# A change to a kernel

A Trainium2 kernel in raw Bass. Each change is traced through the code before it is run; then its result is given, and at the end why.

## The inputs

From the reference program:

~~~python
kernel_name = 'mk_macaron_d4_jaxref_r8_278f67'
~~~

The reference program's inputs, by name, type and shape:

~~~text
L0_attn_x: float32 [1, 2048, 128]
L0_attn_Wq: float32 [128, 1024]
L0_attn_Wk: float32 [128, 256]
L0_attn_Wv: float32 [128, 256]
L0_attn_Wconv: float32 [1536, 4]
L0_attn_Wa: float32 [128, 16]
L0_attn_Walpha: float32 [128, 16]
L0_attn_Wb: float32 [128, 4]
L0_attn_A_log: float32 [16]
L0_attn_dt_bias: float32 [16]
L0_attn_norm_w: float32 [64]
L0_attn_Wo: float32 [1024, 128]
L0_ffn_router_w: float32 [8, 128]
L0_ffn_router_b: float32 [8]
L0_ffn_expert_w: float32 [8, 128, 128]
L0_ffn_expert_b: float32 [8, 128]
L1_attn_W_in: float32 [128, 384]
L1_attn_b_in: float32 [384]
L1_attn_W_out: float32 [128, 128]
L1_attn_b_out: float32 [128]
L1_ffn_rw1: float32 [128, 128]
L1_ffn_rb1: float32 [128]
L1_ffn_rw2: float32 [128, 8]
L1_ffn_rb2: float32 [8]
L1_ffn_we1: float32 [8, 128, 512]
L1_ffn_be1: float32 [8, 512]
L1_ffn_we2: float32 [8, 512, 128]
L1_ffn_be2: float32 [8, 128]
L2_attn_guidance_trajectories: float32 [64, 128]
L2_ffn_router_gate: float32 [8, 128]
L2_ffn_w_gate: float32 [8, 512, 128]
L2_ffn_router_up: float32 [8, 128]
L2_ffn_w_up: float32 [8, 512, 128]
L2_ffn_router_down: float32 [8, 512]
L2_ffn_w_down: float32 [8, 128, 512]
L3_attn_a: float32 [128]
L3_attn_b: float32 [128]
L3_attn_w_out: float32 [128, 128]
L3_attn_b_out: float32 [128]
L3_ffn_router_w: float32 [128, 16]
L3_ffn_wg_r: float32 [16, 128, 32]
L3_ffn_wu_r: float32 [16, 128, 32]
L3_ffn_wd_r: float32 [16, 32, 128]
L3_ffn_wg_s: float32 [2, 128, 64]
L3_ffn_wu_s: float32 [2, 128, 64]
L3_ffn_wd_s: float32 [2, 64, 128]
~~~

## The kernel

This version passes the check below. Parts that the changes do not touch are left out, as marked.

~~~python
import numpy as np
import concourse.bass as bass
from concourse import mybir
from contextlib import ExitStack
F32 = mybir.dt.float32
BF16 = mybir.dt.bfloat16
ACT = mybir.ActivationFunctionType
ALU = mybir.AluOpType
AX = mybir.AxisListType
P = 128
D = 128
T = 2048
TB = 512
NB = T // TB
TPB = TB // P
# ... lines 16 to 18 left out
ROUTERS = 2
EXPERTS = 8
SLOT_TILES = 2 * TPB + EXPERTS - 1
# ... lines 22 to 25 left out
        self.sem, self.start = sem, LEAD
    def at(self, n):
        return n + (self.start + 1)
class Later:
    def __init__(self, counter, by):
        self.counter, self.by, self.sem = counter, by, counter.sem
    def at(self, n):
        return self.counter.at(n + self.by)
# ... lines 34 to 46 left out
        self.bank = [psum[:, b * TB:(b + 1) * TB] for b in range(8)]
        self.two_banks = [psum[:, b * TB:(b + 2) * TB] for b in (0, 2, 4, 6)]
        self.row_pair = [psum[:, b * TB:(b + 2) * TB] for b in (0, 6)]
    def sbuf(self, name, shape, dtype=F32):
        return self.stack.enter_context(self.nc.sbuf_tensor(name, shape, dtype))
    def counter(self, name):
        return self.counters[name]
# ... lines 54 to 127 left out
    def dve_norm(self, dve, n, scale=None):
# ... lines 129 to 135 left out
class Route:
    def __init__(self, k, st, name, experts, routers, topk, denominator, rows, bias=None, later=0, bank=1, by_dma=False):
# ... lines 138 to 140 left out
        G = self.G = TPB * routers
# ... lines 142 to 264 left out
        turned = self.bank1[:, 0:TB // 2].bitcast(BF16)
# ... lines 266 to 283 left out
        self.turned, self.tokens_out = k.counter("tokens_turned"), k.counter("tokens_out")
# ... lines 285 to 506 left out
        at = (i * TPB + j) * ROUTERS + r
# ... lines 508 to 518 left out
class LinearDesk:
    def __init__(self, k, region):
        E, G, W = EXPERTS, TPB * ROUTERS, ROUTERS * EXPERTS
# ... lines 522 to 528 left out
        self.tiles, self.last, self.base = (t(n, [P, W]) for n in ("tiles", "last", "base"))
        self.slot, self.position = t("slot", [P, TPB, W]), t("position", [P, 2 * G])
# ... lines 531 to 545 left out
        self.tiles, self.last, self.base = (t(n, [P, E]) for n in ("tiles", "last", "base"))
        self.slot, self.position = t("slot", [P, TPB, E]), t("position", [P, 2 * TPB])
# ... lines 548 to 553 left out
        self.k, self.gather, self.mix, self.turn, self.add, self.added, self.passed = k, gather, mix, turn, add, added, passed
# ... lines 555 to 592 left out
        self.scale = w["b"] if stage == "A3" else None
# ... lines 594 to 717 left out
def two_ahead(eng, main, steps, route_step, norm_step, begun=False, norm_after=None, route_after=None, between=None):
# ... lines 719 to 761 left out
        spread, scale, used = (k.counter(x) for x in ("spread", "scaled", "expert_used"))
        y_ready, x_done = k.counter("y_ready"), k.counter("x_done")
# ... lines 764 to 904 left out
            def add_to_x(n):
                dve.wait_ge(y_ready.sem, y_ready.at(n))
                xb = k.x[:, bass.ts(n, TB)]
                dve.scalar_tensor_tensor(xb, bank_y[n % 2], 0.5, xb, ALU.mult, ALU.add).then_inc(x_done.sem, 1)
# ... lines 909 to 919 left out
def sorted_silu_ffn(k, w, loads=(), begun=None, follows=None, leave=False):
    nc, C = k.nc, 4
    TILES, RING, LAST, AHEAD = SLOT_TILES, 6, NB * SLOT_TILES - 1, 2
# ... lines 923 to 928 left out
        turned = st("turned", [P, TILES, P])
# ... lines 930 to 941 left out
        y_ready, y_out = k.counter("y_ready"), k.counter("y_out")
        y_kept = [k.counter(f"y_kept_{g}") for g in range(4)]
        y_here, y_mixed, y_turned, x_done = (k.counter(x) for x in ("y_here", "y_mixed", "y_turned", "y_added"))
# ... lines 945 to 949 left out
        def dma(counter, n):
            return counter.start + 16 * n
# ... lines 952 to 971 left out
        def add_to_x(dve, n, bank):
            xb = k.x[:, bass.ts(n, TB)]
            dve.wait_ge(y_turned.sem, y_turned.at(n))
            dve.scalar_tensor_tensor(xb, bank[:, :], 0.5, xb, ALU.mult, ALU.add).then_inc(x_done.sem, 1)
# ... lines 976 to 1293 left out
        for counter in counters:
# ... lines 1295 to 1304 left out
        last = NB - 1
# ... lines 1306 to 1309 left out
def sorted_linear_ffn(k, w, loads=(), begun=None, follows=None, left=None):
    nc, C, HALVES, RING = k.nc, 4, 2 * TPB, 6
    TILES = ROUTERS * SLOT_TILES
# ... lines 1313 to 1315 left out
    with ExitStack() as s:
# ... lines 1317 to 1319 left out
        turned = st("turned", [P, 2, 4, P])
# ... lines 1321 to 1332 left out
        down_made, down_used, y_turned, x_done = (k.counter(x) for x in ("lin_down_made", "lin_down_used", "lin_y_turned", "x_done"))
# ... lines 1334 to 1336 left out
        def dma(counter, n):
            return counter.start + 16 * n
# ... lines 1339 to 1611 left out
        def _(act):
# ... lines 1613 to 1623 left out
            def scale_gate(n, j):
                act.wait_ge(gathered[j % 2].sem, dma(gathered[j % 2], 4 * (2 * n + j // 2 + 1)))
                act.activation(back[:, j % 2, 0, :], back[:, j % 2, 0, :], ACT.Copy,
                               scale=d.share[:, n, 0, j * ROUTERS:j * ROUTERS + 1]).then_inc(scaled.sem, 1)
# ... lines 1628 to 1697 left out
        def _(dve):
# ... lines 1699 to 1711 left out
            def use_down(n, q):
# ... lines 1713 to 1717 left out
                for e in range(4):
# ... lines 1719 to 1721 left out
                    if half == 0 and e == 0:
                        last = dve.tensor_scalar(y[:, j, :], here, share, None, ALU.mult)
                    else:
                        last = dve.scalar_tensor_tensor(y[:, j, :], here, share, y[:, j, :], ALU.mult, ALU.add)
                last.then_inc(down_used.sem, 1)
            def add_to_x(n):
                xb = k.x[:, bass.ts(n, TB)]
                dve.wait_ge(y_turned.sem, y_turned.at(n))
                dve.scalar_tensor_tensor(xb, k.bank[0][:, :], 0.5, xb, ALU.mult, ALU.add).then_inc(x_done.sem, 1)
# ... lines 1731 to 1799 left out
    for counter in stored:
        counter.start += 16 * NB * TILES // RING
    for counter in gathered:
# ... lines 1803 to 1806 left out
def shared_routed_ffn(k, w, loads=(), begun=None, follows=None):
    nc, C = k.nc, 4
    C1 = C + 1
    with ExitStack() as s:
# ... lines 1811 to 1821 left out
        gate_scaled, used, x_done = k.counter("scaled"), k.counter("expert_used"), k.counter("x_done")
# ... lines 1823 to 1831 left out
        def routed(i, step, last=NB - 1):
# ... lines 1833 to 1936 left out
        def _(dve):
# ... lines 1938 to 1947 left out
            def add_to_x(n):
                dve.wait_ge(used.sem, used.at(n * C1 + C))
                xb = k.x[:, n * TB:(n + 1) * TB]
                dve.scalar_tensor_tensor(xb, bank_y[:, :], 0.5, xb, ALU.mult, ALU.add).then_inc(x_done.sem, 1)
# ... lines 1952 to 1975 left out
def scan_attention(k, w, follows):
    nc = k.nc
    with ExitStack() as s:
# ... lines 1979 to 1984 left out
        y_ready, x_done = k.counter("y_ready"), k.counter("x_done")
# ... lines 1986 to 1991 left out
        def _(pe):
            def project(n):
                pe.wait_ge(scanned.sem, scanned.at(n))
                pe.wait_ge(x_done.sem, x_done.at(n - 2))
                pe.matmul(k.bank[2 + n % 2 * 4][:, :], w["w_out"], y[:, n * TB + 1:(n + 1) * TB + 1],
                          start=True, stop=True).then_inc(y_ready.sem, 1)
# ... lines 1998 to 2028 left out
        def _(dve):
# ... lines 2030 to 2034 left out
            def add_to_x(n):
                dve.wait_ge(y_ready.sem, y_ready.at(n))
                xb = k.x[:, n * TB:(n + 1) * TB]
                dve.scalar_tensor_tensor(xb, k.bank[2 + n % 2 * 4][:, :], w["b_out"], xb, ALU.add,
                                         ALU.add).then_inc(x_done.sem, 1)
# ... lines 2040 to 2059 left out
def window_attention(k, w, follows=None):
    nc, G, NT = k.nc, 64, T // P
    V = P + G
    with ExitStack() as s:
# ... lines 2064 to 2089 left out
        def two_banks(b, at=0):
# ... lines 2091 to 2096 left out
        def _(pe):
# ... lines 2098 to 2103 left out
            def project(b):
                if b == 0:
                    pe.wait_ge(guide_ready.sem, guide_ready.at(0))
                pe.wait_ge(deviation.sem, deviation.at(b))
                for t in range(TPB):
                    mm = pe.matmul(two_banks(b)[:, t, P:V], k.x[:, tile(b, t) * P:(tile(b, t) + 1) * P], guide_turned[:, :],
                                   start=True, stop=True)
                mm.then_inc(projected.sem, 1)
# ... lines 2112 to 2185 left out
        def _(act):
# ... lines 2187 to 2203 left out
            def exponentials(b):
                for t in range(TPB):
                    i = tile(b, t)
                    last = act.activation(parts[:, i, P:V], parts[:, i, P:V], ACT.Exp, scale=along[:, i:i + 1],
                                          accum_out=total[:, i:i + 1])
                last.then_inc(exped.sem, 1)
            def mix(b):
                act.wait_ge(sum_ready.sem, sum_ready.at(b))
                for t in range(TPB):
                    i = tile(b, t)
                    last = act.activation(mixed[:, i, :], two_banks(b)[:, t, 0:V], ACT.Copy, scale=wsum[:, i:i + 1])
# ... lines 2215 to 2245 left out
        def _(dve):
# ... lines 2247 to 2258 left out
            def normalise(b):
# ... lines 2260 to 2263 left out
                for t in range(TPB):
                    i = tile(b, t)
                    last = dve.tensor_scalar(xn[:, i, :], two_banks(b)[:, t, 0:V], rstd[:, i:i + 1], None, ALU.mult)
# ... lines 2267 to 2270 left out
            def values(b):
# ... lines 2272 to 2279 left out
                for t in range(TPB):
                    i = tile(b, t)
                    last = dve.tensor_scalar(parts[:, i, P:V], parts[:, i, P:V], blend[:, i:i + 1], None, ALU.mult)
# ... lines 2283 to 2288 left out
            def add_to_x(b):
                dve.wait_ge(out_ready.sem, out_ready.at(b))
                xb = k.x[:, b * TB:(b + 1) * TB]
                dve.tensor_tensor(xb, k.bank[4][:, :], xb, ALU.add).then_inc(done.sem, 1)
# ... lines 2293 to 2336 left out
def softmax_attention(k, w, scratch, follows=None):
    nc = k.nc
    HEADS, HD, GH = 16, 8, 4
    GROUPS, KT, QB = HEADS // GH, T // P, NB
    STEPS = GROUPS * QB
    SCALE = HD ** -0.5
    TILES_OF = KT * GH
    PAIRS_OF = 2 * GH * TPB
    AHEAD = PAIRS_OF + 8
    M_ROW = 72
    OPERANDS, ROW_OPERANDS, STORES = 12, 24, 8
    FIRST_OPERANDS = 3 * NB + 9
    q_parts, k_parts, row_parts, inverse_rows = scratch
    with ExitStack() as s:
# ... lines 2351 to 2356 left out
        k_ops = st("k_ops", [P, 2, GH, T], BF16)
# ... lines 2358 to 2366 left out
        probs = k.probs[:, :].rearrange("p (b h t) -> p b h t", b=2, h=GH)
# ... lines 2368 to 2371 left out
        max_parts = low("max_parts", [P, P], BF16)
        max_rows = low("max_rows", [3 * GH * TPB, P], BF16)
        sums = low("sums", [P, 2, TB])
        inverse = low("inverse", [P, GH * TB // P])
        by_sum = low("by_sum", [P, TB])
        row_high.append(low("row_high_q", [P, TB], BF16))
        row_whole = [sums[:, 0, :], sums[:, 1, :]]
        names = ("qk_pre", "qk_out", "qk_split", "v_pre", "v_out", "v_ready",
# ... lines 2380 to 2389 stand in the diff
        def pair_at(m):
            i, hp = m // PAIRS_OF, m % 2
# ... lines 2392 to 2398 stand in the diff
                for qp in range(2):
                    for kp in range(2):
                        at = 32 * h + 16 * qp + 8 * kp
                        eng.dma_start(row_q[g % 2][at:at + 8, :], row_parts[qp, :, g * GH + h, :]).then_inc(rows_loaded[g % 2].sem, 16)
        with nc.Block() as block:
            @block.sync
            def _(sp):
# ... lines 2406 to 2417 left out
                def load_row_keys(g):
                    if g > 1:
                        sp.wait_ge(row_scores.sem, row_scores.at(PAIRS_OF * (g - 1) * QB - 1))
# ... lines 2421 to 2425 left out
                def load_operands(g, parts):
                    if g > 1:
                        sp.wait_ge(scores.sem, scores.at(TILES_OF * (g - 1) * QB - 1))
# ... lines 2429 to 2436 left out
                def load_first_keys(n):
                    sp.wait_ge(kept[n % 2].sem, dma(kept[n % 2], (n // 2 + 1) * STORES))
                    if n == 0:
                        sp.wait_ge(ones_made.sem, ones_made.at(0))
# ... lines 2441 to 2450 left out
                def put_max(i):
                    sp.wait_ge(max_out.sem, max_out.at(i))
                    if i > 0:
                        sp.wait_ge(max_loaded.sem, dma(max_loaded, i))
                    sp.dma_start(q_ops[M_ROW:M_ROW + 3, i // QB % 2, i % QB, :, :].rearrange("p h t -> p (h t)"),
                                 max_rows[:, :]).then_inc(max_loaded.sem, 16)
                def deal_sums(i):
                    sp.wait_ge(sums_out.sem, sums_out.at(i))
                    if i > 0:
                        sp.wait_ge(inverse_back.sem, dma(inverse_back, GH * i))
                    sp.dma_start(inverse[:, :], sums[HD:P:32, i % 2, :]).then_inc(sums_dealt.sem, 16)
                def spread_inverse(i):
                    sp.wait_ge(inverted.sem, inverted.at(i))
                    if i > 0:
                        sp.wait_ge(normalised.sem, normalised.at(i - 1))
                    sp.dma_start(inverse_rows.rearrange("h (a t) -> (h a) t", a=32), inverse[:, :]).then_inc(inverse_kept.sem, 16)
                    sp.wait_ge(inverse_kept.sem, dma(inverse_kept, i + 1))
# ... lines 2468 to 2473 stand in the diff
                    load_first_keys(n)
                    if n == 0:
                        load_first_queries(slice(0, 1), loaded[0])
                put_max(0)
                load_first_queries(slice(1, NB), queries_loaded)
                for i in range(STEPS):
                    g = i // QB + 1
# ... lines 2481 to 2486 stand in the diff
                        load_operands(g, (i % QB,))
                    if g < GROUPS and i % QB == 0:
                        load_row_keys(g)
                    if g < GROUPS and i % QB == 1:
                        load_row_queries(sp, g)
            @block.gpsimd
            def _(pool):
# ... lines 2494 to 2502 left out
                def split_max(i):
                    n = GH * TPB
                    pool.wait_ge(neg_made.sem, neg_made.at(i))
# ... lines 2506 to 2515 left out
                def values(g):
                    if g > 1:
                        pool.wait_ge(summed.sem, summed.at((g - 1) * QB * KT - 1))
                    bias = w["v_bias"][:, g * 32:(g + 1) * 32].rearrange("p (h d) -> p h d", d=HD)
                    for half in range(2):
                        at = slice(half * KT // 2, (half + 1) * KT // 2)
                        last = pool.tensor_tensor(v_group[g % 2][:, at, :, 0:HD],
# ... lines 2523 to 2558 left out
            def _(pe):
                def item(n, which):
                    at = 5 * n + which
                    if at > 3:
                        drained = (at - 4) // 5, (at - 4) % 5
                        if drained[1] < 2:
                            pe.wait_ge(row_out.sem, row_out.at(2 * drained[0] + drained[1]))
                        elif drained[1] < 4:
                            pe.wait_ge(out.sem, out.at(2 * drained[0] + drained[1] - 2))
                        else:
                            pe.wait_ge(v_out.sem, v_out.at(drained[0]))
                    if which == 0:
                        pe.wait_ge(norm.normed.sem, norm.normed.at(n))
                    into = k.bank[2 + at % 4]
                    tokens = xn[:, n * TB:(n + 1) * TB]
                    if which < 2:
                        pe.matmul(into[:, :], w["row_k" if which == 0 else "row_q"], tokens, start=True, stop=True).then_inc(row_pre.sem, 1)
                    elif which < 4:
                        pe.matmul(into[:, :], w["qk"][:, which - 2, :], tokens, start=True, stop=True).then_inc(pre.sem, 1)
                    else:
# ... lines 2579 to 2581 left out
                        mm.then_inc(v_pre.sem, 1)
                def row_pair(m):
                    i, hp, qt, kb = pair_at(m)
                    g = i // QB
                    if m == 0:
                        pe.wait_ge(norm.normed.sem, norm.normed.at(NB - 1))
                    if m < PAIRS_OF and m % 8 == 0:
                        pe.wait_ge(row_made.sem, row_made.at(max(2 * kb, 1)))
                    elif m == PAIRS_OF:
                        pe.wait_ge(row_made.sem, row_made.at(2 * NB - 1))
                    elif m % (PAIRS_OF * QB) == 0:
                        pe.wait_ge(rows_loaded[g % 2].sem, dma(rows_loaded[g % 2], ROW_OPERANDS * ((g + 1) // 2)))
                    if m > 1:
                        pe.wait_ge(row_max.sem, row_max.at(m - 2))
                    for h in (2 * hp, 2 * hp + 1):
                        rows = slice(32 * h, 32 * h + 32)
                        at = i % QB * TB + qt * P
# ... lines 2599 to 2611 stand in the diff
                        elif i == 1:
                            pe.wait_ge(queries_loaded.sem, dma(queries_loaded, 9))
# ... lines 2614 to 2621 stand in the diff
                    pe.wait_ge(expd.sem, expd.at(i * TILES_OF + (kt * GH + GH - 1)))
                    if kt == 0:
                        pe.wait_ge(sums_out.sem, sums_out.at(i - 1))
                        pe.wait_ge(v_ready.sem, v_ready.at(g))
                    for h in range(GH):
                        mm = pe.matmul(k.bank[5][32 * h:32 * h + 32, :], v_group[g % 2][:, kt, h, :],
                                       probs[:, kt % 2, h, :], start=(kt == 0), stop=(kt == KT - 1))
                    mm.then_inc(summed.sem, 1)
                def turn_last():
                    pe.wait_ge(sums_out.sem, sums_out.at(STEPS - 1))
                    for j in range(TPB):
                        mm = pe.transpose(k.bank[2][:, j * P:(j + 1) * P], sums[:, LAST, j * P:(j + 1) * P], k.ident[:, :])
                    mm.then_inc(max_turned.sem, 1)
                    pe.wait_ge(inverted.sem, inverted.at(STEPS - 1))
                    for j in range(TPB):
# ... lines 2637 to 2649 stand in the diff
                norm.pe_variance(pe, NB - 1)
                item(0, 2)
                item(0, 3)
                norm.pe_spread(pe, NB - 1)
                for at in range(4, 7):
                    item(at // 5, at % 5)
                for m in range(PAIRS_OF):
                    row_pair(m)
# ... lines 2658 to 2664 stand in the diff
                    row_pair(m)
                for i in range(STEPS):
                    for m in range(TILES_OF):
                        kt, h = m // GH, m % GH
# ... lines 2669 to 2681 stand in the diff
                        if h < GH - 1:
                            continue
                        if i == STEPS - 1 and ahead:
                            if kt == 0:
                                pe.wait_ge(row_max.sem, row_max.at(PAIRS_OF * STEPS - 1))
                            ahead.pe(pe, {0: "centre", 2: "variance", 4: "spread", 5: "hidden", 7: "logits", 8: "by_token",
                                          10: "turn"}.get(kt))
                            if kt == 0:
                                ahead.second.pe_centre(pe, 1)
                            elif kt == 2:
                                pe.wait_ge(ahead.norm.copied.sem, ahead.norm.copied.at(1))
                                ahead.second.pe_variance(pe, 1)
                            elif kt == 4:
# ... lines 2695 to 2713 stand in the diff
                    made = k.bank[2 + (5 * n + which) % 4]
                    if which < 2:
                        at = 2 * n + which
                        act.wait_ge(row_pre.sem, row_pre.at(at))
                        act.wait_ge(row_made.sem, row_made.at(at - 2))
                        bias = w["row_bias"][:, which:which + 1]
                        act.activation(row_whole[which], made[:, :], ACT.Identity, bias=bias)
                        act.activation(row_high[which][:, :], made[:, :], ACT.Identity, bias=bias).then_inc(row_out.sem, 1)
                    elif which < 4:
# ... lines 2723 to 2726 left out
                        if n > 1:
                            act.wait_ge(kept[n % 2].sem, dma(kept[n % 2], STORES * (n // 2)))
                        act.activation(parts[:, n % 2, j, 0, :], made[:, :], ACT.Identity,
                                       bias=w["qk_bias"][:, j:j + 1]).then_inc(out.sem, 1)
                    else:
                        act.wait_ge(v_pre.sem, v_pre.at(n))
                        act.activation(v_all[n // 2][:, n % 2 * TPB:(n % 2 + 1) * TPB, :].rearrange("p t c -> p (t c)"), made[:, :],
                                       ACT.Copy).then_inc(v_out.sem, 1)
                def max_rows_out(i):
# ... lines 2736 to 2752 stand in the diff
                    if at == 2:
                        norm.act_deviation(act, NB - 1)
                    item(at // 5, at % 5)
                max_rows_out(0)
                for i in range(STEPS):
                    for m in range(TILES_OF):
# ... lines 2759 to 2761 left out
                        if m == TURN_AT * GH + 3 and i + 1 < STEPS:
                            max_rows_out(i + 1)
                        if i == STEPS - 1 and ahead and m % GH == GH - 1:
# ... lines 2765 to 2772 left out
                act.wait_ge(max_turned.sem, max_turned.at(STEPS + 1))
                act.activation(sums[:, LAST, :], k.bank[3][:, :], ACT.Copy).then_inc(sums_out.sem, 1)
            @block.vector
            def _(dve):
                def row_operand(n, which):
                    rows, less = row_of[which]
                    dve.wait_ge(row_out.sem, row_out.at(2 * n + which))
                    dve.scalar_tensor_tensor(rows[:, n * TB:(n + 1) * TB], row_high[which][:, :], w["row_less"][:, less:less + 1],
                                             row_whole[which], ALU.mult, ALU.add).then_inc(row_made.sem, 1)
                def row_highest(m):
                    i, hp, qt, kb = pair_at(m)
                    dve.wait_ge(row_scores.sem, row_scores.at(m))
                    into = highest[:, i % 2, :, kb:kb + 1].rearrange("p (h q) o -> p h (q o)", q=TPB)[:, 2 * hp:2 * hp + 2, qt:qt + 1]
                    dve.tensor_reduce(into, k.row_pair[hp].rearrange("p (h t) -> p h t", h=2), AX.X, ALU.max).then_inc(row_max.sem, 1)
                    if m % PAIRS_OF == PAIRS_OF - 1:
                        dve.drain()
                        dve.wait_ge(max_split.sem, max_split.at(i - 1))
                        dve.tensor_reduce(neg_max[:, :], highest[:, i % 2, :, :], AX.X, ALU.max,
                                          negate=True).then_inc(neg_made.sem, 1)
                def invert(i):
                    dve.wait_ge(sums_dealt.sem, dma(sums_dealt, i + 1))
                    dve.reciprocal(inverse[:, :], inverse[:, :]).then_inc(inverted.sem, 1)
                def divide_last():
                    dve.wait_ge(max_turned.sem, max_turned.at(STEPS))
                    by_token = k.bank[2][:, :].rearrange("p (a m) -> p a m", m=32)
                    dve.reciprocal(inverse[:, :].unsqueeze(2), by_token[:, :, HD:HD + 1])
# ... lines 2799 to 2812 stand in the diff
                norm.dve_norm(dve, NB - 1)
                row_operand(1, 0)
                row_operand(1, 1)
# ... lines 2816 to 2820 left out
                for i in range(STEPS):
                    for kt in range(KT):
                        pair = AHEAD + PAIRS_OF * i + 2 * kt
                        if kt == 4 and i > 0:
                            invert(i - 1)
                        if pair < PAIRS_OF * STEPS:
                            row_highest(pair)
                        if i == STEPS - 1 and ahead:
                            ahead.dve(dve, {3: "invert", 4: "norm", 8: "choose", 10: "weigh", 11: "place"}.get(kt))
                            if kt == 3:
# ... lines 2831 to 2851 stand in the diff
def gated_kernel_attention(k, w, scratch, by_head, follows):
    gates = GateTables(k, w, by_head)
    tiles = ChunkTiles(k, scratch, by_head)
    project_and_convolve(k, w, scratch, gates, tiles)
    run_chunks(k, w, gates, tiles, follows)
class GateTables:
# ... lines 2858 to 2875 left out
    def wait_tiles(self, eng):
        for kept in self.kept:
            eng.wait_ge(kept.sem, kept.start + 16 * NB * 12 // 4)
# ... lines 2879 to 2894 left out
        act.activation(z, z, ACT.Exp, scale=-1.0)
        act.activation(tmp, tmp, ACT.Exp, scale=-1.0)
# ... lines 2897 to 2939 left out
class ChunkTiles:
    def __init__(self, k, scratch, by_head):
        G, R, HD, PAIRS = 4, 4, 64, 2
# ... lines 2943 to 2987 left out
def project_and_convolve(k, w, scratch, gates, tiles):
    nc = k.nc
    TILES, KTILE = 12, 8
# ... lines 2991 to 3003 left out
        k.counter(n) for n in ("gka_made", "gka_copied", "gka_haloed", "gka_convolved", "gka_taps_ready"))
    kept = [k.counter(f"gka_kept_{b}") for b in range(4)]
    silu, squared, z_made, z_out, sums_made, sums_out = (k.counter(n) for n in (
# ... lines 3007 to 3012 left out
    with nc.Block() as block:
# ... lines 3014 to 3058 left out
        def _(act):
            def copy(n, j):
# ... lines 3061 to 3067 left out
                act.activation(acc[:, s, :], banks[s][:, :], ACT.Copy,
                               scale=w["conv"][:, 4 * j + 3:4 * j + 4]).then_inc(copied.sem, 1)
# ... lines 3070 to 3127 left out
        def _(dve):
            def sums(n):
# ... lines 3130 to 3182 left out
def run_chunks(k, w, tables, tiles, follows):
    nc = k.nc
    G, R, HD, PAIRS = 4, 4, 64, 2
# ... lines 3186 to 3195 left out
     o_turned, oT_ready, y_ready, x_done) = (k.counter(n) for n in names)
# ... lines 3197 to 3199 left out
    def all_of(dma, c, n=1):
# ... lines 3201 to 3209 left out
    with ExitStack() as s:
# ... lines 3211 to 3235 left out
        def _(pe):
# ... lines 3237 to 3312 left out
            def project(c):
                pe.wait_ge(oT_ready.sem, oT_ready.at(c * 2 + 1))
                for i in range(8):
                    mm = pe.matmul(k.bank[7][:, 0:CH], w["out"][:, i, :], oT[:, i, :], start=(i == 0), stop=(i == 7))
                mm.then_inc(y_ready.sem, 1)
# ... lines 3318 to 3370 left out
        def _(act):
# ... lines 3372 to 3377 left out
            def o_copies(c, last=False):
                act.wait_ge(o_turned.sem, o_turned.at(c * 2 - 1))
                act.wait_ge(u_made.sem, u_made.at(c * 6 + 5))
                for half in (1, 0):
                    into = lambda t: t[:, :, :, half, :].rearrange("q p r f -> q (p r) f")
# ... lines 3383 to 3402 left out
            def oT_copies(c):
                act.wait_ge(y_ready.sem, y_ready.at(c - 1))
                for p in range(PAIRS):
                    act.wait_ge(o_turned.sem, o_turned.at(c * 2 + p))
                    act.activation(flat(oT[:, 4 * p:4 * p + 4, :]), k.bank[7 - p][:, :], ACT.Copy,
                                   scale=w["norm_w"]).then_inc(oT_ready.sem, 1)
# ... lines 3409 to 3484 left out
        def _(dve):
# ... lines 3486 to 3506 left out
            def keys_values(c, b, again=True):
# ... lines 3508 to 3512 left out
                for v, col in ((0, 20), (1, 16)):
                    for p in range(PAIRS):
                        last = dve.tensor_tensor(kv[b][:, p, v, :, :], cols[:, v, 2 * p:2 * p + 2, :],
# ... lines 3516 to 3540 left out
            def factor_of_o(c):
# ... lines 3542 to 3545 left out
                for p in range(PAIRS):
                    a = t["alpha"][:, :, 8 * p:8 * p + 8].rearrange("p c (h r) -> p r (c h)", h=2)
                    last = dve.tensor_tensor(o_var[:, p, :, :], o_var[:, p, :, :], a, ALU.mult)
                last.then_inc(factor_ready.sem, 1)
            def add_to_x(c):
                dve.wait_ge(y_ready.sem, y_ready.at(c))
                xb = k.x[:, bass.ts(c, CH)]
                dve.tensor_tensor(xb, k.bank[7][:, 0:CH], xb, ALU.add).then_inc(x_done.sem, 1)
# ... lines 3554 to 3603 left out
ROUTE_STEPS = ("logits", "logits_out", "by_token", "shifted", "exped", "weighed", "turned", "rows")
COUNTERS = (
    ["ln_centred", "ln_copied", "ln_squared", "ln_variance", "ln_deviation", "ln_inverted", "ln_spread", "ln_normed"]
    + [f"{r}_{x}" for r in ("route", "down_route", "wide_route") for x in ROUTE_STEPS]
    + ["rows_kept", "spread", "scaled", "expert_used", "y_ready", "x_done", "router_pre", "router_hidden",
       "hidden_pre", "hidden_done", "gate_ready", "up_ready", "gate_silu", "inter_ready", "scan_input", "scanned", "win_guide_size", "win_guide_unit", "win_guide_turned", "win_guide_ready",
# ... lines 3610 to 3616 stand in the diff
        "loaded", "steps_here", "since_here", "gates", "decay_made", "turned", "kv", "kd", "scores", "masked",
        "u", "x", "x_since", "x_used", "o_out", "state_decayed", "state_made", "state", "o_var", "o_sd", "o_factor",
        "o_scaled", "o_turned", "oT", "y", "x_done")]
)
EITHER = dict(zip(
    ["route_weighed", "route_turned", "route_rows"] + ["gka_" + x for x in (
        "made", "copied", "convolved", "silu", "k_squared", "haloed", "taps_ready", "z_made", "z_out", "loaded", "steps_here", "since_here",
        "gates", "decay_made", "turned", "kv", "kd", "scores", "masked", "u", "x", "x_since", "x_used")],
# ... lines 3625 to 3631 left out
EITHER.update(zip(["qk_pre", "qk_out", "qk_split", "v_pre", "v_out", "v_ready", "row_scores", "row_max", "max_split", "max_turned", "max_out",
# ... lines 3633 to 3646 left out
def pieces(**a):
# ... lines 3648 to 3661 left out
    out = {
        "const": {
            "centre": eye - f(1 / D), "mean": np.full((P, P), 1 / D, f), "ident": eye,
            "ln_eps": np.full((P, 1), LN_EPS, f),
            "before": np.triu(np.full((P, P), 1 / P, f), 1), "tile_no": np.tile(np.arange(16, dtype=f)[None], (P, 1)),
# ... lines 3667 to 3704 left out
        "A0": {
# ... lines 3706 to 3708 left out
            "out": t(a["L0_attn_Wo"][tile_features()].reshape(8, P, D), 1, 0, 2).reshape(P, -1),
# ... lines 3710 to 3714 left out
        "conv_rows": {
            "taps": np.tile(t(conv_by_tile(a["L0_attn_Wconv"])[2::3], 0, 2, 1).reshape(1, -1), (P, 1)),
        },
        "A1": {
            "qk": a["L1_attn_W_in"][:, 0:256],
            "qk_bias": a["L1_attn_b_in"][0:256].reshape(2, P).T,
            "row_k": np.repeat(a["L1_attn_W_in"][:, 128:160].reshape(D, 4, 1, 8), 4, 2).reshape(D, P),
            "row_q": np.repeat(a["L1_attn_W_in"][:, 0:32].reshape(D, 4, 1, 8), 4, 2).reshape(D, P),
            "row_bias": np.stack([np.repeat(a["L1_attn_b_in"][at:at + 32].reshape(4, 1, 8), 4, 1).reshape(P) for at in (128, 0)], 1),
# ... lines 3724 to 3731 stand in the diff
            "guide_rows": a["L2_attn_guidance_trajectories"],
            "step": eye - np.eye(P, k=1, dtype=f), "step_over": -np.eye(P, k=1 - P, dtype=f),
            "band": np.array([[band_weight(t - j) for t in range(P)] for j in range(P)], f),
# ... lines 3735 to 3740 left out
def tile_features():
    return np.concatenate([np.arange(64) + 64 * (8 * p + 4 * half + r)
                           for p in range(2) for r in range(4) for half in range(2)])
def conv_by_tile(w):
    return w[np.concatenate([tile_features(), np.arange(1024, 1536)])].reshape(12, P, 4)
def packed(group):
    where, at = {}, 0
# ... lines 3748 to 3768 left out
def build(nc, dram, where, x_in, x_out, stages=STAGES):
    with ExitStack() as stack:
# ... lines 3771 to 3794 left out
        k.big_mid = big[:, 16768:21504]
        k.probs = k.sbuf("probs", [P, 8 * TB])
        k.x = k.sbuf("x", [P, T])
        k.xn = k.sbuf("xn", [P, T])
        k.centre, k.mean, k.ident, k.ln_eps, k.before, k.tile_no = (
            piece("const", n) for n in ("centre", "mean", "ident", "ln_eps", "before", "tile_no"))
# ... lines 3801 to 3828 left out
        here, weights_here, x_here, select_here = (stack.enter_context(nc.semaphore(n)) for n in (
# ... lines 3830 to 3894 left out
        for i, (name, groups) in enumerate(stages):
            before, begun = begun, None
# ... lines 3897 to 3934 left out
~~~

## The check

Each version is built for the chip and then run in the instruction-level simulator with its race detector on. The run must end, and the outputs must be finite and agree with the reference within bounds. A version can fail by a data race, a semaphore race, a deadlock, NaN or inf, wrong values, a read of memory that it has not written, or a refusal by the build. The simulator fills memory that was never written with NaN and refuses most reads of bytes that still belong to an earlier tile.

## Change 1, to the kernel above

~~~diff
--- before.py
+++ after.py
@@ -2380,10 +2380,10 @@
                  "max_loaded", "row_scores", "row_max", "max_split", "max_turned", "max_out", "scores", "exponentials",
                  "summed", "sums_out", "sums_dealt", "sums_inverted", "inverse_back", "normalised", "y_ready", "x_done",
                  "ones_made", "inverse_kept",
-                 "neg_made", "row_pre", "row_out", "row_made", "queries_loaded")
+                 "neg_made", "row_pre", "row_out", "row_made", "queries_loaded", "sums_packed")
         (pre, out, split, v_pre, v_out, v_ready, max_loaded, row_scores, row_max, max_split,
          max_turned, max_out, scores, expd, summed, sums_out, sums_dealt, inverted, inverse_back, normalised, y_ready,
-         x_done, ones_made, inverse_kept, neg_made, row_pre, row_out, row_made, queries_loaded) = (k.counter(x) for x in names)
+         x_done, ones_made, inverse_kept, neg_made, row_pre, row_out, row_made, queries_loaded, packed) = (k.counter(x) for x in names)
         kept, loaded, rows_loaded = ([k.counter(f"{x}_{b}") for b in range(2)] for x in ("qk_kept", "operands_loaded", "rows_loaded"))
         def dma(counter, n):
             return n * 16 + counter.start
@@ -2392,7 +2392,24 @@
             return (i, hp, m // 2 % 4, m // 8) if i == 0 else (i, hp, m % PAIRS_OF // 8, m // 2 % 4)
         def last_pair_before(i, kt):
             return min(AHEAD + PAIRS_OF * i + 2 * kt, PAIRS_OF * STEPS) - 1
-        TURN_AT, PROJECT_AT, LAST = 13, 8, (STEPS - 1) % 2
+        TURN_AT, PROJECT_AT, LAST = 13, 10, (STEPS - 1) % 2
+        FIRST_PROJECTED = STEPS - QB
+        attn = k.big_mid[:, 0:T]
+        RING_OF = TILES_OF + 1
+        TURN_SLOT = GH * (TURN_AT + 1)
+        def ring_at(i, m):
+            return i * RING_OF + m + (1 if m >= TURN_SLOT and i + 1 < STEPS else 0)
+        def ring_bank(at):
+            return k.bank[2 + at % 3]
+        def wait_ring(eng, at):
+            before = at - 3
+            if before < 0:
+                return
+            i, slot = divmod(before, RING_OF)
+            if slot == TURN_SLOT and i + 1 < STEPS:
+                eng.wait_ge(max_out.sem, max_out.at(i + 1))
+            else:
+                eng.wait_ge(expd.sem, expd.at(i * TILES_OF + slot - (1 if slot > TURN_SLOT and i + 1 < STEPS else 0)))
         ahead = follows(k, Carve(k.big_low[:, 0:8 * TB]), later=0, banks=(1, 6), apart=6, token_bank=0, copied_later=NB) if follows else None
         def load_row_queries(eng, g):
             for h in range(GH):
@@ -2468,6 +2485,12 @@
                     for h in range(GH):
                         sp.dma_start(by_sum[32 * h:32 * h + HD, :],
                                      inverse_rows[h:h + 1, :].to_broadcast([HD, TB])).then_inc(inverse_back.sem, 16)
+                def pack_sums(i):
+                    g, qb = divmod(i, QB)
+                    sp.wait_ge(normalised.sem, normalised.at(i))
+                    for h in range(GH):
+                        at = HD * (g * GH + h)
+                        sp.dma_start(attn[at:at + HD, qb * TB:(qb + 1) * TB], sums[32 * h:32 * h + HD, i % 2, :]).then_inc(packed.sem, 16)
                 for n in range(NB):
                     for j in range(2):
                         store_parts(n, j)
@@ -2481,6 +2504,7 @@
                     if i > 0:
                         deal_sums(i - 1)
                         spread_inverse(i - 1)
+                        pack_sums(i - 1)
                     if i + 1 < STEPS:
                         put_max(i + 1)
                     if g < GROUPS and i % QB < 3:
@@ -2599,13 +2623,19 @@
                         mm = pe.matmul(k.row_pair[hp][:, (h % 2) * TB:(h % 2 + 1) * TB], row_q[g % 2][rows, at:at + P],
                                        row_k[g % 2][rows, kb * TB:(kb + 1) * TB], start=True, stop=True)
                     mm.then_inc(row_scores.sem, 1)
-                def turn_max(i, before):
+                def turn_max(i):
                     pe.wait_ge(max_split.sem, max_split.at(i))
-                    pe.wait_ge(row_max.sem, row_max.at(before))
-                    pe.transpose(k.bank[6][:, 0:P // 2].bitcast(BF16), max_parts[:, :],
+                    if i == 0:
+                        pe.wait_ge(row_max.sem, row_max.at(PAIRS_OF - 1))
+                        into = k.bank[6]
+                    else:
+                        at = (i - 1) * RING_OF + TURN_SLOT
+                        wait_ring(pe, at)
+                        into = ring_bank(at)
+                    pe.transpose(into[:, 0:P // 2].bitcast(BF16), max_parts[:, :],
                                  k.ident_bf[:, :]).then_inc(max_turned.sem, 1)
                 def score(i, m):
-                    g, kt, h, at = i // QB, m // GH, m % GH, i * TILES_OF
+                    g, kt, h = i // QB, m // GH, m % GH
                     if m == 0:
                         if i == 0:
                             pe.wait_ge(loaded[0].sem, dma(loaded[0], FIRST_OPERANDS))
@@ -2614,8 +2644,8 @@
                         elif i % QB == 0:
                             pe.wait_ge(loaded[g % 2].sem, dma(loaded[g % 2], OPERANDS * ((g + 1) // 2) + (FIRST_OPERANDS if g == 2 else 0)))
                         pe.wait_ge(max_loaded.sem, dma(max_loaded, i + 1))
-                    pe.wait_ge(expd.sem, expd.at(at + (m - 3 if m > 2 else (-1, -3, -2)[m])))
-                    pe.matmul(k.bank[2 + m % 3][:, :], k_ops[:, g % 2, h, kt * P:(kt + 1) * P],
+                    wait_ring(pe, ring_at(i, m))
+                    pe.matmul(ring_bank(ring_at(i, m))[:, :], k_ops[:, g % 2, h, kt * P:(kt + 1) * P],
                               q_ops[:, g % 2, i % QB, h, :], start=True, stop=True).then_inc(scores.sem, 1)
                 def sum_values(i, kt):
                     g = i // QB
@@ -2637,13 +2667,19 @@
                         mm = pe.transpose(k.bank[3][:, j * P:(j + 1) * P], by_sum[:, j * P:(j + 1) * P], k.ident[:, :])
                     mm.then_inc(max_turned.sem, 1)
                 def project(i, before):
-                    if i < STEPS - 1:
-                        pe.wait_ge(normalised.sem, normalised.at(i))
-                    else:
-                        pe.wait_ge(sums_out.sem, sums_out.at(STEPS))
+                    qb = i % QB
+                    pe.wait_ge(packed.sem, dma(packed, GH * (i + 1)))
                     pe.wait_ge(row_max.sem, row_max.at(before))
-                    pe.matmul(k.bank[7][:, :], w["out"][:, i // QB * D:(i // QB + 1) * D], sums[:, i % 2, :],
+                    pe.matmul(k.bank[7][:, :], w["out"][:, 0:D], attn[:, qb * TB:(qb + 1) * TB],
                               start=True, stop=True).then_inc(y_ready.sem, 1)
+                def project_last():
+                    others = (GROUPS - 1) * GH * HD
+                    pe.wait_ge(packed.sem, dma(packed, GH * (STEPS - 1)))
+                    pe.wait_ge(x_done.sem, x_done.at(QB - 2))
+                    pe.matmul(k.bank[7][:, :], w["out"][0:others, 0:D], attn[0:others, (QB - 1) * TB:T], start=True, stop=False)
+                    turn_last()
+                    pe.wait_ge(sums_out.sem, sums_out.at(STEPS))
+                    pe.matmul(k.bank[7][:, :], w["out"][:, D:2 * D], sums[:, LAST, :], start=False, stop=True).then_inc(y_ready.sem, 1)
                 norm.pe_centre(pe, NB - 1)
                 item(0, 0)
                 item(0, 1)
@@ -2658,7 +2694,7 @@
                     at = 7 + m // 2
                     if m % 2 == 1 and at < 5 * NB:
                         item(at // 5, at % 5)
-                turn_max(0, PAIRS_OF - 1)
+                turn_max(0)
                 for m in range(PAIRS_OF, AHEAD):
                     if m == PAIRS_OF + 1:
                         pe.wait_ge(max_out.sem, max_out.at(0))
@@ -2669,13 +2705,9 @@
                         score(i, m)
                         pair = AHEAD + PAIRS_OF * i + 2 * kt
                         more = pair < PAIRS_OF * STEPS
-                        if h == 1 and kt == TURN_AT + 1 and more:
-                            pe.wait_ge(max_out.sem, max_out.at(i + 1))
-                            row_pair(pair - 1)
                         if h == 2:
-                            if kt == PROJECT_AT + 1 and more:
-                                if i > 0:
-                                    pe.wait_ge(x_done.sem, x_done.at(i - 1))
+                            if kt == PROJECT_AT + 1 and more and i > FIRST_PROJECTED:
+                                pe.wait_ge(x_done.sem, x_done.at(i - 1 - FIRST_PROJECTED))
                                 row_pair(pair - 1)
                             if i > 0 or kt > 0:
                                 sum_values(i if kt > 0 else i - 1, (kt - 1) % KT)
@@ -2695,19 +2727,16 @@
                                 ahead.second.pe_spread(pe, 1)
                             elif kt == 5:
                                 ahead.pe(pe, "tokens")
+                        if kt == TURN_AT and i + 1 < STEPS:
+                            turn_max(i + 1)
                         if more:
                             row_pair(pair)
-                        if kt == PROJECT_AT:
-                            if i > 0:
-                                project(i - 1, last_pair_before(i, kt))
-                        elif kt == TURN_AT:
-                            if i + 1 < STEPS:
-                                turn_max(i + 1, last_pair_before(i, kt))
+                        if kt == PROJECT_AT and i > FIRST_PROJECTED:
+                            project(i - 1, last_pair_before(i, kt))
                         elif more:
                             row_pair(pair + 1)
                 sum_values(STEPS - 1, KT - 1)
-                turn_last()
-                project(STEPS - 1, PAIRS_OF * STEPS - 1)
+                project_last()
             @block.scalar
             def _(act):
                 def item(n, which):
@@ -2736,17 +2765,19 @@
                     act.wait_ge(max_turned.sem, max_turned.at(i))
                     if i > 0:
                         act.wait_ge(max_loaded.sem, dma(max_loaded, i))
-                    act.activation(max_rows[:, :], k.bank[6][0:3 * GH * TPB, 0:P // 2].bitcast(BF16),
+                    turned = k.bank[6] if i == 0 else ring_bank((i - 1) * RING_OF + TURN_SLOT)
+                    act.activation(max_rows[:, :], turned[0:3 * GH * TPB, 0:P // 2].bitcast(BF16),
                                    ACT.Copy).then_inc(max_out.sem, 1)
                 def exponential(i, m):
                     kt, h = m // GH, m % GH
                     act.wait_ge(scores.sem, scores.at(i * TILES_OF + m))
                     if h == 0 and (i > 0 or kt > 1):
                         act.wait_ge(summed.sem, summed.at(i * KT + kt - 2))
-                    act.activation(probs[:, kt % 2, h, :], k.bank[2 + m % 3][:, :], ACT.Exp, scale=SCALE).then_inc(expd.sem, 1)
+                    act.activation(probs[:, kt % 2, h, :], ring_bank(ring_at(i, m))[:, :], ACT.Exp, scale=SCALE).then_inc(expd.sem, 1)
                 def copy_sums(i):
                     act.wait_ge(summed.sem, summed.at(i * KT + (KT - 1)))
-                    act.wait_ge(y_ready.sem, y_ready.at(i - 2))
+                    if i > 1:
+                        act.wait_ge(packed.sem, dma(packed, GH * (i - 1)))
                     act.activation(sums[:, i % 2, :], k.bank[5][:, :], ACT.Copy).then_inc(sums_out.sem, 1)
                 norm.act_square(act, NB - 1)
                 for at in range(5 * NB):
@@ -2799,14 +2830,10 @@
                     dve.drain()
                     dve.tensor_tensor(by_sum[:, :].rearrange("p (a m) -> p a m", m=32), by_token,
                                       inverse[:, :].unsqueeze(2).to_broadcast([P, GH * TPB, 32]), ALU.mult).then_inc(inverted.sem, 1)
-                def add_to_x(i):
-                    dve.wait_ge(y_ready.sem, y_ready.at(i))
-                    xb = k.x[:, i % QB * TB:(i % QB + 1) * TB]
-                    if i // QB < GROUPS - 1:
-                        last = dve.tensor_tensor(xb, k.bank[7][:, :], xb, ALU.add)
-                    else:
-                        last = dve.scalar_tensor_tensor(xb, k.bank[7][:, :], w["out_bias"], xb, ALU.add, ALU.add)
-                    last.then_inc(x_done.sem, 1)
+                def add_to_x(qb):
+                    dve.wait_ge(y_ready.sem, y_ready.at(qb))
+                    xb = k.x[:, qb * TB:(qb + 1) * TB]
+                    dve.scalar_tensor_tensor(xb, k.bank[7][:, :], w["out_bias"], xb, ALU.add, ALU.add).then_inc(x_done.sem, 1)
                 row_operand(0, 0)
                 row_operand(0, 1)
                 norm.dve_invert(dve, NB - 1)
@@ -2831,21 +2858,22 @@
                                 ahead.second.dve_invert(dve, 1)
                             elif kt == 4:
                                 ahead.second.dve_norm(dve, 1)
-                        if kt == PROJECT_AT and i > 0:
-                            add_to_x(i - 1)
+                        if kt == PROJECT_AT and i > FIRST_PROJECTED:
+                            add_to_x(i - 1 - FIRST_PROJECTED)
                         if pair < PAIRS_OF * STEPS:
                             row_highest(pair + 1)
                 divide_last()
-                add_to_x(STEPS - 1)
+                add_to_x(QB - 1)
     for name, n in (*((f"qk_kept_{b}", NB // 2 * STORES) for b in range(2)),
                     ("queries_loaded", 9), ("operands_loaded_0", FIRST_OPERANDS + OPERANDS), ("operands_loaded_1", GROUPS // 2 * OPERANDS),
-                    ("rows_loaded_0", ROW_OPERANDS), ("rows_loaded_1", GROUPS // 2 * ROW_OPERANDS), ("max_loaded", STEPS), ("sums_dealt", STEPS - 1), ("inverse_kept", STEPS - 1), ("inverse_back", GH * (STEPS - 1))):
+                    ("rows_loaded_0", ROW_OPERANDS), ("rows_loaded_1", GROUPS // 2 * ROW_OPERANDS), ("max_loaded", STEPS), ("sums_dealt", STEPS - 1), ("inverse_kept", STEPS - 1), ("inverse_back", GH * (STEPS - 1)),
+                    ("sums_packed", GH * (STEPS - 1))):
         k.counters[name].start += 16 * n
     norm.passed()
     k.passed({"qk_pre": 2 * NB, "qk_out": 2 * NB, "qk_split": 2 * NB, "v_pre": NB, "v_out": NB, "v_ready": GROUPS,
               "row_scores": STEPS * PAIRS_OF, "row_max": STEPS * PAIRS_OF, "max_split": STEPS, "max_turned": STEPS + 2,
               "max_out": STEPS, "scores": STEPS * TILES_OF, "exponentials": STEPS * TILES_OF, "summed": STEPS * KT,
-              "sums_out": STEPS + 1, "sums_inverted": STEPS, "normalised": STEPS - 1, "y_ready": STEPS, "x_done": STEPS,
+              "sums_out": STEPS + 1, "sums_inverted": STEPS, "normalised": STEPS - 1, "y_ready": QB, "x_done": QB,
               "ones_made": 1, "neg_made": STEPS, "row_pre": 2 * NB, "row_out": 2 * NB, "row_made": 2 * NB})
 CH = 128
 NCH = T // CH
@@ -3610,7 +3638,7 @@
        "win_values", "win_summed", "win_scaled", "win_mixed", "win_guided", "win_guided_out", "win_out", "win_done", "qk_pre", "qk_out", "qk_split", "qk_kept_0", "qk_kept_1", "operands_loaded_0", "operands_loaded_1", "rows_loaded_0", "rows_loaded_1",
        "max_loaded", "sums_dealt", "sums_inverted", "inverse_back",
             "row_scores", "row_max", "max_split", "max_turned", "max_out", "scores", "exponentials", "summed",
-            "sums_out", "normalised", "v_pre", "v_out", "v_ready", "ones_made", "inverse_kept", "neg_made", "row_pre", "row_out", "row_made", "queries_loaded"]
+            "sums_out", "normalised", "v_pre", "v_out", "v_ready", "ones_made", "inverse_kept", "neg_made", "row_pre", "row_out", "row_made", "queries_loaded", "sums_packed"]
     + ["gka_" + x for x in (
         "made", "copied", "convolved", "kept_0", "kept_1", "kept_2", "kept_3", "silu", "k_squared", "haloed", "taps_ready",
         "z_made", "z_out", "sums_made", "sums_out", "act_step", "dve_step", "steps_turned", "rows_kept",
@@ -3724,8 +3752,8 @@
             "row_less": np.stack([np.tile(np.repeat(np.array(rest, f), 8), 4) for rest in ((0, -1, 0, -1), (0, 0, -1, -1))], 1),
             "v": a["L1_attn_W_in"][:, 256:384],
             "v_bias": np.tile(a["L1_attn_b_in"][None, 256:384], (P, 1)),
-            "out": np.concatenate([np.concatenate([a["L1_attn_W_out"].reshape(4, 4, 8, D), np.zeros((4, 4, 24, D), f)], 2)
-                                   .reshape(4, P, D)[g] for g in range(4)], 1),
+            "out": np.concatenate([a["L1_attn_W_out"],
+                                   np.concatenate([a["L1_attn_W_out"].reshape(4, 4, 8, D)[3], np.zeros((4, 24, D), f)], 1).reshape(P, D)], 1),
             "out_bias": a["L1_attn_b_out"][:, None],
         },
         "A2": {
~~~

### Trace

1. The hunks, in order.
   - Names: new counter `sums_packed`, held as `packed`.
   - Constants: `PROJECT_AT` 8 to 10. New `FIRST_PROJECTED`, `attn` in `big_mid[:, 0:T]`, `RING_OF`, `TURN_SLOT`, `ring_at`, `ring_bank`, `wait_ring`, over PSUM banks 2 to 4.
   - Sync queue: `pack_sums(i)`, four DMAs from `sums` to `attn`, each `then_inc(packed.sem, 16)`, called after `spread_inverse(i - 1)`.
   - PE: `turn_max` moves from bank 6 into the ring; `score` uses the ring; `project` reads `attn`; `project_last` is new; the deferred row pairs change.
   - ACT: `max_rows_out` and `exponential` read ring banks; `copy_sums` waits on `packed` instead of `y_ready`.
   - DVE: `add_to_x` runs for four blocks only.
   - Totals: `y_ready` and `x_done` become QB; `sums_packed` gets `GH * (STEPS - 1)`.
   - Weights: `out` becomes [128, 256].

2. Constants: STEPS = 16, QB = 4, KT = 16, GH = 4, TILES_OF = 64, PAIRS_OF = 32, AHEAD = 40. Hence FIRST_PROJECTED = 12, RING_OF = 65, TURN_SLOT = 56, LAST = 1.

3. Does the ring index agree between PE and ACT? In step 0, m = 0..55 takes slots 0..55, the turn takes 56, and m = 56..63 takes 57..64. Step 1 starts at 65. PE calls `turn_max(i + 1)` after h = 3 of kt = 13, that is after m = 55, at `i * 65 + 56`. ACT reads the same slot through `(i + 1 - 1) * RING_OF + TURN_SLOT`. Step 15 has no turn and uses 975 + m. The indices agree.

4. Does `wait_ring` free the right bank? Slot 56 waits for slot 53, `expd` of m = 53. Slot 57 (m = 56) waits for m = 54. Slot 59 (m = 58) has before = 56 and waits `max_out.at(i + 1)`. Slot 60 has before = 57 and subtracts one, giving m = 56. Step 1 slot 0 (at 65) has before 62, so m = 61 of step 0, the earlier user of that bank. The first three slots wait for nothing. The old `expd.at(-1)` was already the starting value, and score 0 waits on `max_loaded`, which follows `max_out(0)`, issued by ACT after its items. This closes.

5. Can the earlier turn hang? `turn_max(i + 1)` needs the last pair of step i + 1, number 32i + 63. That is `pair + 1` at kt = 11, since 40 + 22 + 1 = 63. PE issues it two kt earlier than the turn, and DVE reduces it at kt = 11. For i = 14 it is 511, the last. No cycle here.

6. Do the deferred pairs still number correctly? The skip at kt = 10 and the catch-up at kt = 11 both test `i > FIRST_PROJECTED`. For i = 13, pair 476 is issued at kt = 10 and 477 at kt = 11. For i = 14, pair 509 is issued at kt = 11, where `more` holds with pair = 510. For i = 15 `more` is false throughout. Bank 7 is protected by `row_max.at(pair - 1)` before `project` and by `x_done` before the next odd pair. The order is kept.

7. Can `project(i - 1)` at kt = 10 hang on `packed`? The pack follows `normalised(i - 1)`. The old code waited for the same increment earlier, at kt = 8, so any queue order that served it there serves it at kt = 10. The sync queue issues the pack before `put_max(i + 1)`, which itself cannot run before kt = 13. No cycle.

8. Are the projected values right? Head 4g + h lands in rows 8(4g + h) onward, matching plain `L1_attn_W_out`. `project` runs for steps 12 to 14, blocks 0 to 2, over all 128 rows. `project_last` takes rows 0:96 of block 3, from packs 3, 7 and 11, then adds group 3 from `sums[:, 1, :]` with zero-padded weight rows. `start=True, stop=False` followed by `start=False` in bank 7 forms one group; the transposes between go to banks 2 and 3. Other users of `big_mid` lie in left-out lines.

9. The new DMA counter is traced next. `pack_sums(i)` waits only for `normalised.at(i)`, then issues four DMAs, raising `packed` by 64 in all. Nothing in it waits on `packed`. Compare `put_max`, with `if i > 0: sp.wait_ge(max_loaded.sem, dma(max_loaded, i))` before its DMA, and `spread_inverse`, which waits on `inverse_kept` itself.

10. The readers of the counter: `project(i)` waits for 64(i + 1), all packs issued so far, since pack i + 1 needs `copy_sums(i + 1)`, which needs PE sums issued after that project. This one is exact. `project_last` waits for 15 packs, the total, also exact.

11. `copy_sums(i)` waits `dma(packed, GH * (i - 1))`, meant as packs 0 to i - 2. For i = 2 the threshold is start + 64, pack 0. Could pack 1 be in flight at that time? Pack 1 follows `normalised(1)`, from `inverted(1)`, `sums_dealt(1)`, `sums_out(1)`, that is `copy_sums(1)`, which has no wait on `packed` because of `if i > 1`. This happens in step 2; `copy_sums(2)` follows the last sum of step 2. So pack 1 may be issued before that wait passes, and no step of its chain waits on `packed` for pack 0.

12. Does the shared sync queue order the two? The Trainium skill's DMA page says completion is not FIFO per issuing engine, and that two DMAs in flight on one semaphore can let a wait pass before the earlier has landed. So no wait on `packed` orders pack 1's increments after pack 0's, and the 64 that `copy_sums(2)` waits for can be counted from pack 1's as well.

13. A middle trip: `copy_sums(7)` waits for packs 0 to 5. Pack 6 needed `copy_sums(6)`, which waited only for packs 0 to 4 and made no demand on pack 5. Pack 6 can thus supply increments for pack 5's threshold. PE's waits on `packed` begin only at step 13, so no other wait on `packed` separates them earlier.

14. Weighing: ring, turn, deferred pairs and projection arithmetic hold on the printed lines. The fault is the wait in `copy_sums`, which increments of two successive packs can meet. It is present structurally from i = 2 to i = 12, whatever the actual timing, and a detector of semaphore ordering should report it there. The forecast is a semaphore race on `sums_packed`.

Verdict before the run: it fails with a semaphore race (chance of passing: 12 in 100).

### Result

The version failed with a semaphore race.

~~~text
SemaphoreRace: Activation (I-15466) waits for semaphore $193 sums_packed >= 68, which can be met by SP (I-9100) (incremented it to 20), SP (I-9101) (incremented it to 36), SP (I-9102) (incremented it to 52), SP (I-9103) (incremented it to 68) and also by SP (I-9139) (incremented it to 84), SP (I-9140) (incremented it to 100), SP (I-9141) (incremented it to 116), SP (I-9142) (incremented it to 132): on hardware the wait may pass after either.
~~~

## Trying a fix

Steps 11 and 12 found it: the Activation wait for `sums_packed` >= 68 is `copy_sums(2)`, I-9100 to I-9103 are pack 0, and I-9139 to I-9142 are pack 1. A repair must order each pack's increments after the previous pack's completion, as `put_max` does.

~~~diff
--- before.py
+++ after.py
@@ -2488,4 +2488,6 @@
                 def pack_sums(i):
                     g, qb = divmod(i, QB)
+                    if i > 0:
+                        sp.wait_ge(packed.sem, dma(packed, GH * i))
                     sp.wait_ge(normalised.sem, normalised.at(i))
                     for h in range(GH):
~~~

Before pack i the sync queue now waits for all 4i earlier DMAs, so its increments follow those that every threshold on `packed` counts. The new wait rests only on DMAs already issued, so it adds no cycle, and no total changes. The remaining risk is a fault that the race hid, above all another user of `big_mid` in left-out lines. The likely outcome is a pass. Chance of passing: 82 in 100.

The patched version passed the check.

The pass confirms the added wait: each pack is issued only after all earlier ones have landed. The patched version was not run on a chip. This cures the race. A counter per half of `sums` would be another mend, so "must" in the sentence before the patch is too strong. The forecast's "every threshold" is too wide: `project(i)` waits for `GH * (i + 1)` DMAs, and so counts pack i itself.

## Why change 1 failed

An increment that a wait does not count is harmless when it is ordered after the wait, or after the increments that the wait counted. The Trainium skill's DMA page names the danger otherwise: DMAs in flight together on one semaphore can fill a wait early. Before the change `copy_sums` waited on `y_ready`, raised by the matmuls that read `sums`. On `packed`, the count that `copy_sums(2)` waits for does not by itself show that pack 0 has read `sums[:, 0, :]` before the overwrite.

The trace in hindsight. The forecast of the trace was right, by the real cause. Steps 11 and 12 decided it, and step 13's recount holds. Step 1 is false in "`turn_max` moves from bank 6 into the ring": for i = 0 the code keeps `into = k.bank[6]`. Its line on ACT has the same exception: `max_rows_out(0)` reads `k.bank[6]`, not a ring bank. Step 8 left the other users of `big_mid` open, in left-out lines; the patched version keeps `attn` there and passes, so for the simulator that doubt closes. The same pass agrees with steps 4 to 7 on ring slots, pair order and the absence of a hang.

To carry over. When a wait is moved onto a counter raised by DMAs, check that each increment which the wait does not count is ordered after the wait, or after the increments that it counts. Where a threshold lags one group behind, both groups can still be in flight at the wait and neither order holds, both groups can meet it.
